# A change to a kernel

A Trainium2 kernel in raw Bass. Each change is traced through the code before it is run; then its result is given, and at the end why.

## The inputs

From the reference program:

~~~python
kernel_name = 'mk_flamingo_gated_d2_seqx_r8_b63ef2'
~~~

The reference program's inputs, by name, type and shape:

~~~text
x: float32 [8, 256, 256]
ctx_2048: float32 [8, 64, 256]
g_xattn: float32 [2]
g_ffn: float32 [2]
L0_xattn_Wq: float32 [256, 256]
L0_xattn_Wg: float32 [256, 256]
L0_xattn_bg: float32 [256]
L0_xattn_Wkv: float32 [512, 256]
L0_xattn_Wo: float32 [256, 256]
L0_ffn_router_w: float32 [8, 256]
L0_ffn_w_gate: float32 [8, 256, 176]
L0_ffn_w_up: float32 [8, 256, 176]
L0_ffn_w_down: float32 [8, 176, 256]
L0_ffn_sw_gate: float32 [256, 704]
L0_ffn_sw_up: float32 [256, 704]
L0_ffn_sw_down: float32 [704, 256]
L0_ffn_shared_gate_w: float32 [256]
L1_xattn_Wq: float32 [256, 256]
L1_xattn_bq: float32 [256]
L1_xattn_Wkv: float32 [256, 512]
L1_xattn_bkv: float32 [512]
L1_xattn_Wp: float32 [256, 256]
L1_xattn_bp: float32 [256]
L1_ffn_router_w: float32 [16, 256]
L1_ffn_gate_w: float32 [16, 176, 256]
L1_ffn_up_w: float32 [16, 176, 256]
L1_ffn_down_w: float32 [16, 256, 176]
L1_ffn_shared_gate_w: float32 [704, 256]
L1_ffn_shared_up_w: float32 [704, 256]
L1_ffn_shared_down_w: float32 [256, 704]
L1_ffn_se_gate_w: float32 [1, 256]
~~~

## The kernel

This version passes the check below. Parts that the changes do not touch are left out, as marked.

~~~python
import math
from contextlib import ExitStack
import concourse.bass as bass
from concourse import mybir
F32 = mybir.dt.float32
F16 = mybir.dt.float16
I16 = mybir.dt.int16
I32 = mybir.dt.int32
U32 = mybir.dt.uint32
ACT = mybir.ActivationFunctionType
ALU = mybir.AluOpType
AX = mybir.AxisListType.X
P = 128
D = 256
# ... lines 15 to 26 left out
def gated_flamingo(nc, a, out):
# ... lines 28 to 50 left out
    with ExitStack() as ctx:
# ... lines 52 to 55 left out
        PS = ctx.enter_context(nc.psum_tensor("PS", [P, 8, 512], F32))
# ... lines 57 to 158 left out
                fn(0, s)
            if rounds > 0:
                with eng.Fori(0, rounds) as i:
                    for s in range(unroll):
                        fn(i * unroll, lead + s)
            for s in range(lead + rounds * unroll, total):
                fn(0, s)
        def at_least(eng, s, base, n):
            if isinstance(base, int) and base + n <= 0:
                return
            assert isinstance(base, int) or n > 0, "a wait on a register's value has to be positive"
            if isinstance(s, Count):
                s, n = s.sem, n + s.start
            if isinstance(base, int):
                if base + n > 0:
                    eng.wait_ge(s, base + n)
            else:
                eng.wait_ge(s, base + n)
        def meet(eng, n):
            eng.drain().then_inc(phase, 1)
            eng.wait_ge(phase, 3 * n)
        brow32 = xnf[0:LO_ROW + 1, 0:3, :]
        brow_hi = xnf[0:LO_ROW + 1, 4:6, :].rearrange("p t d -> p (t d)").bitcast(F16)[:, 0:3 * D].rearrange("p (n d) -> p n d", d=D)
        w0f, w1f, ctxf = reg32[:, 0:2560], reg32[:, 2560:4608], reg32[:, 4608:5632]
        w0v = w0f.rearrange("p (c n) -> p c n", c=C)
        W0_PARTS = (slice(2 * D, 4 * D), slice(0, 2 * D), slice(4 * D, 5 * D))
        w1v = w1f.rearrange("p (c n) -> p c n", c=C)
        rwf = [reg32[:, 5632:5632 + C * 9], reg32[:, 5664:5664 + C * 17]]
        def inside(base, s, lo, hi):
            return not isinstance(base, int) or lo <= base + s < hi
        def bc(ap, n):
            return ap.unsqueeze(len(ap.shape)).broadcast_to(list(ap.shape) + [n])
        kv_ps = sem("kv_ps"); kv_parts = sem("kv_parts"); kv_k = sem("kv_k"); kv_kh = sem("kv_kh")
        kv_kl = sem("kv_kl"); sum_ps = sem("sum_ps"); sum_f = sem("sum_f"); sum_hi = sem("sum_hi")
        nm_ready = sem("nm_ready"); rows_ready = sem("rows_ready")
        a_xn = sem("a_xn"); a_xT = sem("a_xT"); a_xh = sem("a_xh"); a_xl = sem("a_xl"); a_qg = sem("a_qg")
        a_act = sem("a_act"); a_phi = sem("a_phi"); a_phih = sem("a_phih"); a_phil = sem("a_phil")
        a_nd = sem("a_nd"); a_og = sem("a_og"); a_ogT = sem("a_ogT"); a_ogh = sem("a_ogh")
        a_ogl = sem("a_ogl"); a_out = sem("a_out"); a_x = sem("a_x")
        la_e, la_r, la_phi, la_att, la_og = (low32[:, i] for i in range(5))
        la_t = (low32[:, 5], low32[:, 6])
        la_z = sm[:, 0:2, :]
        la_x = [(wkh[:, 2 * u], wkh[:, 2 * u + 1]) for u in range(2)]
        la_ph, la_pl, la_oh, la_ol = (wkh[:, 4 + i] for i in range(4))
        def stats(*tiles):
            nc.vector.drain()
            for n, t in enumerate(tiles):
                nc.vector.bn_stats(bst[:, n, :], x_sb[:, t, :])
            nc.vector.drain()
            for n, t in enumerate(tiles):
                nc.vector.bn_aggr(mv[:, t, :], bst[:, n, :])
        def stats_end(first, end):
            nc.vector.drain()
            nc.vector.tensor_scalar(ve[:, first:end], mv[:, first:end, 1], LN_EPS, None, ALU.add).then_inc(stats_ready, 1)
        EARLY = LATE = 4
        ADD_STEPS = (3, 3, 5, 5, 9, 9, 10, 11, 11, 12, 14, 14, 15, 15, 16, 16)
        PAIRS_LEAD, LAST_PAIRS = 2, NT + 3
        STATS_STEPS = {4: (0, 1), 6: (2, 3), 10: (4, 5)}
        def mm3(out_, lhs, rhs, more=False, begun=False):
            for c in range(C):
                for n, (i, j) in enumerate(HL):
                    last = nc.tensor.matmul(out_, lhs(i, c), rhs(j, c), start=(c == 0 and n == 0 and not begun),
                                            stop=(c == C - 1 and n == 2 and not more))
            return last
        def bias_rows(out_, rows, skip=False):
            return nc.tensor.matmul(out_, ones_h[:, :], rows, start=False, stop=True, skip_group_check=skip)
        KSH = SFULL + 1
        BLK = T // 512
        NSH = BLK * KSH
        HALF = KSH
        HR = 4
        def both(name, *first):
            s = sem(name)
            return Count(s, 0), Count(s, first[0])
        r_xn = both("r_xn", NT // 2)
        r_xT = both("r_xT", NT // 2)
        r_xh = both("r_xh", NT // 2)
        r_xl = both("r_xl", NT // 2)
        r_lg = both("r_lg", NT // 2)
        r_lgc = both("r_lgc", NT // 2)
# ... lines 239 to 245 stand in the diff
            return next(i + 1 for i, end in enumerate(NM_ENDS[l]) if 2 * j < end)
        r_shift = both("r_shift", 1)
        r_exp = both("r_exp", 1)
        r_sel = both("r_sel", 1)
        r_wd = both("r_wd", 1)
        r_count = both("r_count", 1)
        r_past = both("r_past", 1)
        r_texp = both("r_texp", 1)
        r_slots = both("r_slots", 1)
        r_rows = both("r_rows", TOPK[0])
        r_list = both("r_list", 1)
        r_numbers = both("r_numbers", 1)
        r_ids = both("r_ids", 1)
        r_place = both("r_place", 1)
        r_tiles = both("r_tiles", 1)
        stored = both("stored", 16 * (NT // 2))
        wstored = both("wstored", 32)
        s_gu = both("s_gu", NSH)
        s_silu = both("s_silu", NSH)
        s_h = both("s_h", NSH)
        s_hh = both("s_hh", NSH)
        s_hl = both("s_hl", NSH)
        s_d = both("s_d", NSH)
        s_accr = both("s_accr", BLK)
        e_xT = both("e_xT", NG[0])
        e_xh = both("e_xh", NG[0])
        e_xl = both("e_xl", NG[0])
        e_gu = both("e_gu", NG[0])
        e_silu = both("e_silu", NG[0])
        e_h = both("e_h", NG[0])
        e_hT = both("e_hT", NG[0])
        e_hh = both("e_hh", NG[0])
        e_hl = both("e_hl", NG[0])
        e_d = both("e_d", NG[0])
        e_y = both("e_y", NG[0])
        XR = (4, 8)
        CR = 4
        e_ld = list(zip(*(both(f"e_ld{u}", 32 * len(range(u, NG[0], XR[0])) if u < XR[0] else 0) for u in range(XR[1]))))
        e_st = list(zip(*(both(f"e_st{u}", 16 * len(range(u, NG[0], 2))) for u in range(2))))
        c_ld, pair_ld = (list(w) for w in zip(*(both(f"c_ld{r}", 16 * TOPK[0] * NT // CR) for r in range(CR))))
        pair_ld += [Count(sem(f"pair_ld{m}"), 0) for m in range(CR, 2 * CR)]
        PAIR_SEMS = len(pair_ld)
        c_used = both("c_used", NT)
        xnf_flat = xnf[:, :, :].rearrange("p t d -> p (t d)")
        wqp32 = wqp[:, :, :, :].rearrange("p h c n -> p (h c n)").bitcast(F32)
        xg = [[w[:, 2 * PK[l] * u:2 * PK[l] * (u + 1)].rearrange("p (r d) -> p r d", d=PK[l]) for w, places in
               ((xnf_flat, min(XR[l], NT * D // (2 * PK[l]))), (wqp32, 1)) for u in range(places)][:XR[l]] for l in range(2)]
        onehot_r = xnf_flat.bitcast(F16).rearrange("p (k r t) -> p k r t", k=4, t=NT)
        onehot_c = [w0_as_f32.bitcast(F16)[:, 0:TOPK[l] * NT * NS[l]].rearrange("p (k j t) -> p k j t", k=TOPK[l], t=NT)
                    for l in range(2)]
        numbers = [w.rearrange("p (r t) -> p r t", t=NT) for w in
                   (region[:, half - 5120:half - 5120 + P * NT], ctxT[:, :, :, :].rearrange("p h c n -> p (h c n)"))]
        yb = [w0_as_f32[:, 512 * u:512 * (u + 1)] for u in range(2)]
        expert_of = [w0_as_f32[:, 1024:1024 + NS[l] * E[l]].rearrange("p (j e) -> p j e", e=E[l]) for l in range(2)]
        FIRST_ROWS = EXP_COLS // 2 - 7 * 4 * D
        yr = [reg32[:, first:first + 4 * D].rearrange("p (t k d) -> p t k d", k=TOPK[0], d=D)
              for first in (*range(FIRST_ROWS, EXP_COLS // 2, 4 * D), half // 2)]
        GU_PLACES = E[1] * 4 * EG // 2 // D
        first_place = [*range(0, 2 * NT, 2), *range(GU_PLACES, GU_PLACES + 2 * NT - 2, 2), 2 * NT]
        y_pair = [reg32[:, n * D:(n + 2) * D].rearrange("p (t d) -> p t d", d=D) for n in first_place]
        past_ready = sem("past_ready")
        table_zeroed = sem("table_zeroed")
        wv = [sm[:, 12 + u, 0:2] for u in range(2)]
        wtmp = [bst2[:, u, :, :] for u in range(2)]
        def token_rows(ap, t, n, cols):
            r = t * P + (P if t >= NT // 2 else 0)
            return ap[r:r + n * P, cols].rearrange("(n p) d -> p n d", p=P)
        CHOICES = 1
        FRONT_FROM = (0, 1)
        LIST_STEP = tuple(CHOICES + k + 4 for k in TOPK)
        FIRST_STEPS = tuple(max(HALF + 2, n + 1) for n in LIST_STEP)
        def route_turn(pe, l, k):
            j = PAIR_ORDER[l][k]
            at_least(pe, r_xn[l], 0, k + 1)
            at_least(pe, r_xd[l], 0, k + 1)
            at_least(pe, r_xl[l], 0, k - 1)
            for c in range(C):
                for i in range(2):
                    last = nc.tensor.transpose(PS[:, TURN_BANKS[l][k % 2], c * TB + i * P:c * TB + (i + 1) * P],
                                               xnf[:, 2 * j + i, c * P:(c + 1) * P], idf[:, :])
# ... lines 326 to 366 left out
        def route_high(act, l, k):
            j = PAIR_ORDER[l][k]
            at_least(act, r_xT[l], 0, k + 1)
            nc.scalar.activation(xnT[:, 0, :, j * TB:(j + 1) * TB],
                                 PS[:, TURN_BANKS[l][k % 2], :].rearrange("p (c n) -> p c n", c=C), ACT.Copy).then_inc(r_xh[l].sem, 1)
# ... lines 372 to 390 left out
        def route_low(dve, l, k):
            j = PAIR_ORDER[l][k]
            at_least(dve, r_xh[l], 0, k + 1)
            nc.vector.tensor_tensor(xnT[:, 1, :, j * TB:(j + 1) * TB],
                                    PS[:, TURN_BANKS[l][k % 2], :].rearrange("p (c n) -> p c n", c=C),
# ... lines 396 to 659 left out
        def ffn_pe(pe, l):
# ... lines 661 to 731 left out
            for s in range(HALF, NSH + 2):
                if s < NSH:
                    shared_gate_up(pe, l, s)
                if l == 0 and s == NSH + 1:
                    pe.wait_ge(p_kpad, 1)
                    at_least(pe, s_h[0], 0, NSH)
                    for n in range(AHEAD):
# ... lines 739 to 792 left out
        def ffn_dve(dve, l):
# ... lines 794 to 831 left out
                                               ALU.mult, ALU.mult).then_inc(s_h[l].sem, 1)
            def shared_low(s):
                u, r = s % 2, (P if s % KSH < SFULL else SREM)
                at_least(dve, s_hh[l], 0, s + 1)
                at_least(dve, s_d[l], 0, s + 1 - HR)
                low = wkh[:, HR + s % HR, :] if r == P else wkh[SREM:2 * SREM, s % HR, :]
                nc.vector.tensor_tensor(low, wk1[0:r, 2 + u, :], wkh[0:r, s % HR, :],
                                        ALU.subtract).then_inc(s_hl[l].sem, 1)
            for s in range(max(HALF + 3, FIRST_STEPS[l])):
                if s == HALF + 2:
                    shared_out(0)
                route_part_dve(dve, l, s)
                if s < HALF:
                    shared_product(s)
                if 1 <= s < HALF + 1:
                    shared_low(s - 1)
            def low_x(base, s):
                at_least(dve, e_xh[l], base, s + 1)
                nc.vector.tensor_tensor(wkh[:, 2 * (s % 2) + 1, :], PS[:, 4 + s % 2, :], wkh[:, 2 * (s % 2), :],
                                        ALU.subtract).then_inc(e_xl[l].sem, 1)
                j = slice(2 * (base + s), 2 * (base + s) + 2) if isinstance(base, int) else bass.ds(base * 2 + 2 * s, 2)
                v = s % 2
                nc.vector.tensor_tensor(wtmp[v][:, :, 0:n_], xg[l][s % XR[l]][:, :, D:D + n_], expert_of[l][:, j, :], ALU.mult)
                dve.drain()
                nc.vector.tensor_reduce(wv[v], wtmp[v][:, :, 0:n_], AX, ALU.add)
                dve.drain()
            def group(base, s):
                u = s % 2
                if inside(base, s, 0, NG[l] - 1):
                    low_x(base, s + 1)
                if inside(base, s, 0, NG[l]):
                    at_least(dve, e_silu[l], base, s + 1)
                    for n in range(2):
                        last = nc.vector.scalar_tensor_tensor(wk1[:, 2 + u, n * EI:(n + 1) * EI], PS[:, 2 * u + n, EI:EG],
                                                              wv[u][:, n:n + 1], wk1[:, u, n * EI:(n + 1) * EI],
                                                              ALU.mult, ALU.mult)
                    last.then_inc(e_h[l].sem, 1)
                if inside(base, s, 1, NG[l] + 1):
                    at_least(dve, e_hh[l], base, s)
                    nc.vector.tensor_tensor(wkh[:, 7 - 2 * u, 0:2 * P], PS[:, 6, 0:2 * P], wkh[:, 6 - 2 * u, 0:2 * P],
                                            ALU.subtract)
                    nc.vector.tensor_tensor(wkh[LOW_AT:LOW_AT + EREM, 6 - 2 * u, 2 * P:4 * P], PS[0:EREM, 6, 2 * P:4 * P],
                                            wkh[0:EREM, 6 - 2 * u, 2 * P:4 * P], ALU.subtract).then_inc(e_hl[l].sem, 1)
                if inside(base, s, 2, NG[l] + 2):
                    at_least(dve, e_d[l], base, s - 1)
                    at_least(dve, e_st[l][u], base * 8, 16 * ((s - 2) // 2))
                    nc.vector.tensor_copy(yb[u], PS[:, 7, :]).then_inc(e_y[l].sem, 1)
            nc.vector.memset(wkh[LOW_AT - 32:LOW_AT, 4::2, 2 * P:4 * P], 0.0)
            dve.drain()
            low_x(0, 0)
            steps(dve, NG[l] + 2, XR[l], XR[l], 3, group)
            for s in range(HALF, NSH + 3):
                i = s - HALF
                if i >= KSH + 2 and (s - 2) % KSH == 0:
                    shared_out((s - 2) // KSH - 1)
                if s < NSH:
                    shared_product(s)
                if l == 0:
                    ahead_dve(dve, i)
                if HALF + 1 <= s < NSH + 1:
                    shared_low(s - 1)
                if l == 0 and s == NSH + 1:
                    for n in range(AHEAD):
                        maxima(dve, n)
                for n in range(NT):
                    if l == 0 and i == ADD_STEPS[n]:
                        combine(n // 2, n % 2)
                if l == 1 and i <= LAST_PAIRS:
                    combine_pairs(i)
                if l == 0 and i in STATS_STEPS:
                    stats(*STATS_STEPS[i])
                    if EARLY - 1 in STATS_STEPS[i]:
                        stats_end(0, EARLY)
        p_v = sem("p_v"); p_vq = sem("p_vq"); p_vT = sem("p_vT"); p_sv = sem("p_sv"); p_wh = sem("p_wh")
        p_k = sem("p_k"); p_kq = sem("p_kq"); p_kT = sem("p_kT"); p_kd = sem("p_kd"); p_kpad = sem("p_kpad"); p_kf = sem("p_kf"); p_ks = sem("p_ks")
        q_xn = sem("q_xn"); q_xT = sem("q_xT"); q_xh = sem("q_xh"); q_xl = sem("q_xl"); q_ps = sem("q_ps")
        q_frac = sem("q_frac"); q_int = sem("q_int"); q_T = sem("q_T"); q_ready = sem("q_ready")
        h_qk = sem("h_qk"); h_max = sem("h_max"); h_exp = sem("h_exp")
        h_pT = [sem(f"h_pT{u}") for u in range(4)]; h_pv = sem("h_pv")
        o_norm = sem("o_norm"); o_T = sem("o_T"); o_hi = sem("o_hi"); o_lo = sem("o_lo"); o_y = sem("o_y"); o_x = sem("o_x")
# ... lines 912 to 918 stand in the diff
                eng.wait_ge(h_pT[n % 4], 16 * (n // 4 + 1))
        GROUPS = NT // 2
        GSTEPS = 2 * PAIRS
        q_row = q_t = xn32[:, 0:2 * D]
        q_hl = xn32[:, 4 * D:6 * D].bitcast(F16).rearrange("p (h n) -> p h n", h=2)
        small = slotv
        q_ic = xn32[:, 8 * D:16 * D].bitcast(F16).rearrange("p (t n) -> p t n", t=2)[:, :, 0:4 * D]
        q_i = q_ic.rearrange("p t (h i d) -> p t h i d", i=4, d=HD)
        o_n = [xn32[:, 2 * D:4 * D], wk1[:, 3, :]]
        q_s = small[:, 2:4, :]
        o_sum = [small[:, 6 + u] for u in range(2)]
        h_nb = [small[:, 10 + u, 0:2] for u in range(3)]
        h_any = [wk1[:, u // 2, u % 2 * (CTX // 2):(u % 2 + 1) * (CTX // 2)].bitcast(F16) for u in range(6)]
        q_iT = [w.bitcast(F16).rearrange("p (g n) -> p g n", n=P) for w in
                (*(xnf[:, 12 + 2 * u:14 + 2 * u, :].rearrange("p t d -> p (t d)") for u in range(2)), xn32[:, 10 * D:12 * D])]
        h_h = [xnf[:, 2 * u:2 * u + 2, :].rearrange("p t d -> p (t d)").bitcast(F16) for u in range(4)] + \
            [wkh[:, 2 * u:2 * u + 2].rearrange("p a b -> p (a b)") for u in range(4)]
        h_p, h_T = h_h[0::2], h_h[1::2]
        h_count = [p_.bitcast(I16) for p_ in h_p]
        k_store = xnf[:, 4:12, :].rearrange("p t d -> p (t d)").bitcast(F16)
        k_rows = [k_store[:, 8 * P * t:8 * P * (t + 1)] for t in range(KT)]
        kf = xnf[:, 12:16, :].rearrange("p t d -> p (t d)")
        def values_pe_products(pe):
            pe.wait_ge(lo_done, 5)
            for m in range(C):
                last = mm3(PS[:, 6 + m, :], lambda i, c: wkv[:, i, c, D + m * P:D + (m + 1) * P],
                           lambda j, c: ctxT[:, j, c, :])
            last.then_inc(p_v, 1)
        v_bank = PS[:, 7, :].bitcast(F16).rearrange("p (m t n) -> p m t n", m=C, t=KT)
        v_rows = [wk1[:, m, 0:CTX // 2].bitcast(F16) for m in range(C)]
        vf = [xnf[:, 8 + 2 * m:10 + 2 * m, :].rearrange("p r d -> p (r d)") for m in range(C)]
        def values_pe_transposes(pe):
            pe.wait_ge(p_vq, 1)
            for m in range(C):
                for t in range(KT):
                    last = nc.tensor.transpose(v_bank[:, m, t], v_rows[m][:, t * P:(t + 1) * P], idh[:, :])
            last.then_inc(p_vT, 1)
        def values_act_weights(act):
            act.wait_ge(p_sv, 1)
            for c in range(C):
                last = nc.scalar.activation(wqp[:, 0, c, D:2 * D], w1v[:, c, 3 * D:4 * D], ACT.Copy,
                                            scale=svw[:, c:c + 1])
            last.then_inc(p_wh, 1)
        def values_act_copies(act):
            act.wait_ge(p_vT, 1)
            for l in range(2):
                act.wait_ge(zeroed[l], 16)
            for m in range(C):
                nc.scalar.activation(Vi[:, :, m * P:(m + 1) * P], v_bank[:, m], ACT.Copy)
        def values_dve_scales(dve):
            dve.wait_ge(p_v, 1)
            for m in range(C):
                nc.vector.tensor_scalar(vf[m], PS[:, 6 + m, :], 1 / SW, bv[:, m:m + 1], ALU.mult, ALU.add)
            dve.drain()
            for m in range(C):
                nc.vector.tensor_reduce(sv[:, m:m + 1], vf[m], AX, ALU.max, apply_absolute_value=True)
            dve.drain()
            nc.vector.tensor_scalar(sv[:, :], sv[:, :], 1 / 127.0, 1e-8, ALU.mult, ALU.max)
            dve.drain()
            nc.vector.tensor_scalar(svw[:, :], sv[:, :], SW * 128.0, None, ALU.mult).then_inc(p_sv, 1)
            nc.vector.reciprocal(sm[:, 7, 0:C], sv[:, :])
        def values_dve_integers(dve):
            dve.drain()
            for m in range(C):
                nc.vector.tensor_scalar(vf[m], vf[m], sm[:, 7, m:m + 1], MAGIC, ALU.mult, ALU.add)
            dve.drain()
            for m in range(C):
                last = nc.vector.tensor_scalar(v_rows[m], vf[m], -MAGIC, None, ALU.add)
            last.then_inc(p_vq, 1)
        def values_dve_weights(dve):
            dve.wait_ge(p_wh, 1)
            for c in range(C):
                nc.vector.scalar_tensor_tensor(wqp[:, 1, c, D:2 * D], w1v[:, c, 3 * D:4 * D], svw[:, c:c + 1],
                                               wqp[:, 0, c, D:2 * D], ALU.mult, ALU.subtract)
        def keys_pe_products(pe, j):
            if j > 0:
                pe.wait_ge(p_kf, j)
            for t in (2 * j, 2 * j + 1):
                bank = PS[:, 7, t % 2 * D:(t % 2 + 1) * D]
                for c in range(C):
                    for n, (i, h) in enumerate(HL):
                        nc.tensor.matmul(bank, ctxT[:, i, c, t * P:(t + 1) * P], wkv[:, h, c, 0:D],
                                         start=(t % 2 == 0 and c == 0 and n == 0), stop=False, skip_group_check=True)
                last = bias_rows(bank, brow[:, BK, :], skip=True)
            last.then_inc(p_k, 1)
        def keys_act_rows(act, j):
            act.wait_ge(p_k, j + 1)
            nc.scalar.activation(kf[:, 2 * j * D:2 * (j + 1) * D], PS[:, 7, :], ACT.Copy).then_inc(p_kf, 1)
        def keys_dve_scales(dve, j):
            s_, r_ = sm[:, 8 + 2 * j:10 + 2 * j, :], sm[:, 4 + 2 * j:6 + 2 * j, :]
            dve.wait_ge(p_kf, j + 1)
            nc.vector.tensor_reduce(s_, kf[:, 2 * j * D:2 * (j + 1) * D].rearrange("p (t h d) -> p t h d", h=HEADS, d=HD),
                                    AX, ALU.max, apply_absolute_value=True)
            dve.drain()
            nc.vector.tensor_scalar(s_, s_, 1.0 / SW / 127.0, 1e-8, ALU.mult, ALU.max)
            dve.drain()
            nc.vector.reciprocal(r_, s_)
            dve.drain()
            nc.vector.tensor_scalar(r_, r_, 1.0 / SW, None, ALU.mult).then_inc(p_ks, 1)
        def keys_pe_transposes(pe, t):
            if t == 0:
                pe.wait_ge(p_kf, 2)
            else:
                pe.wait_ge(p_kd, t)
            pe.wait_ge(p_kq, t // 2 + 1)
            for g in range(PAIRS):
                last = nc.tensor.transpose(PS[:, 7, :].bitcast(F16)[:, g * P:(g + 1) * P],
                                           k_rows[t][:, g * P:(g + 1) * P], idh[:, :])
            last.then_inc(p_kT, 1)
        def keys_act(act, t):
            act.wait_ge(p_kT, t + 1)
            for i in range(2):
                last = nc.scalar.activation(kT[i][:, :, t * P:(t + 1) * P],
                                            PS[:, 7, i * 256:(i + 1) * 256].bitcast(F16)
                                            .rearrange("p (g n) -> p g n", n=P), ACT.Copy, scale=-1.0)
            last.then_inc(p_kd, 1)
        KEY_PARTS, KEYS_AT = 12, 3
        def keys_apart(act, n):
            def clear(w):
                w = w.rearrange("p g (a n) -> p (g a) n", n=P)
                r = w.shape[0]
                return nc.scalar.activation(w, ones_h[0:r, :].unsqueeze(1).broadcast_to([r, w.shape[1], P]), ACT.Copy, scale=0.0)
            if n == 0:
                at_least(act, p_kd, 0, KT)
                for u in range(2):
                    at_least(act, e_st[0][u], 0, 16 * len(range(u, NG[0], 2)))
            g = 2 * (n % 4)
            even = kT[g // 4][:, g % 4:g % 4 + 2, :]
            if n < 4:
                last = nc.scalar.activation(kT_odd[P // 2:P, g:g + 2, :], even[P // 2:P], ACT.Copy)
            elif n < 8:
                last = clear(kT_odd[0:P // 2, g:g + 2, :])
            else:
                last = clear(even[P // 2:P])
            if n == KEY_PARTS - 1:
                last.then_inc(p_kpad, 1)
        def deviations_dve(dve, n, first, end):
# ... lines 1056 to 1063 stand in the diff
            at_least(pe, q_ready, 0, 2 * G)
            for n in range(4):
                last = nc.tensor.transpose(q_bank[:, n * P:(n + 1) * P], q_row[:, n * P:(n + 1) * P], idf[:, :])
            last.then_inc(q_xT, 1)
        def query_products(pe, G, j):
            at_least(pe, q_xl, 0, G + 1)
            out_ = q_bank[:, j * D:(j + 1) * D]
            mm3(out_, lambda i, c: q_hl[:, i, (2 * j + c) * P:(2 * j + c + 1) * P],
                lambda i, c: wqp[:, i, c, 0:D], more=True)
            last = bias_rows(out_, brow[:, BQ, :])
            if j == 1:
# ... lines 1075 to 1080 stand in the diff
                last = nc.tensor.transpose(q_bank.bitcast(F16)[:, g * P:(g + 1) * P],
                                           q_ic[:, t % 2, g * P:(g + 1) * P], idh[:, :])
            last.then_inc(q_T, 1)
        def queries_act(act, G):
            at_least(act, q_xT, 0, G + 1)
            at_least(act, q_ps, 0, G)
            nc.scalar.activation(q_hl[:, 0, :], q_bank, ACT.Copy).then_inc(q_xh, 1)
        def query_copies(act, t):
            at_least(act, q_T, 0, t + 1)
            at_least(act, h_qk, 0, 2 * (t - 2) * PAIRS)
            nc.scalar.activation(q_iT[t % 3].rearrange("p g n -> p (g n)"), q_bank.bitcast(F16),
                                 ACT.Copy).then_inc(q_ready, 1)
        def queries_low(dve, G):
            at_least(dve, q_xh, 0, G + 1)
            at_least(dve, q_ps, 0, G)
            nc.vector.tensor_tensor(q_hl[:, 1, :], q_bank, q_hl[:, 0, :], ALU.subtract).then_inc(q_xl, 1)
        q4 = q_bank.rearrange(heads2, h=HEADS, d=HD)
        def query_largest(dve, G):
            at_least(dve, q_ps, 0, G + 1)
            at_least(dve, q_int, 0, 2 * G)
            nc.vector.tensor_reduce(q_s, q4, AX, ALU.max, apply_absolute_value=True)
        def query_scales(dve, G):
            dve.drain()
            nc.vector.tensor_scalar(q_s, q_s, 0.25 / SW / 127.0, 1e-8, ALU.mult, ALU.max)
            dve.drain()
            nc.vector.reciprocal(small[:, 0:2, :], q_s)
        def query_fractions(dve, G):
            dve.drain()
            nc.vector.tensor_tensor(q_t.rearrange(heads2, h=HEADS, d=HD), q4, bc(small[:, 0:2, :], HD),
                                    ALU.mult).then_inc(q_frac, 1)
        def ahead_pe(pe, i):
            if i == 9:
                at_least(pe, e_y[0], 0, NG[0])
                queries_pe(pe, 0)
            if i == 11:
                for j in range(2):
                    query_products(pe, 0, j)
            if i in (14, 16):
                query_transposes(pe, i // 2 - 7)
        def ahead_act(act, i):
            if i == 9:
                queries_act(act, 0)
            if i in (14, 16):
                query_copies(act, i // 2 - 7)
            if KEYS_AT <= i < KEYS_AT + KEY_PARTS:
                keys_apart(act, i - KEYS_AT)
        def ahead_dve(dve, i):
            if i == 8:
                deviations_dve(dve, 3, 0, EARLY)
            if i == 7:
                nc.vector.memset(q_i[:, :, :, 3, :], 0.0)
            if i == 10:
                queries_low(dve, 0)
            if i == 12:
# ... lines 1135 to 1143 stand in the diff
            o = s // GSTEPS - 1
            return o if s % GSTEPS == j and o >= 0 else None
        def logits(pe, s):
            t, pair = s // PAIRS, s % PAIRS
            if pair == 0:
                at_least(pe, q_ready, 0, t + 1)
            for h in range(2):
# ... lines 1151 to 1164 stand in the diff
                        last = nc.tensor.matmul(w_bank[t % 2][:, head * HD:(head + 1) * HD],
                                                h_T[s % 4][:, (h * KT + k) * P:(h * KT + k + 1) * P],
                                                Vi[:, k, head * HD:(head + 1) * HD], start=(k == 0), stop=(k == KT - 1))
# ... lines 1168 to 1174 stand in the diff
            def project(o, j):
                at_least(pe, o_lo, 0, o + 1)
                out_ = o_bank[:, j * D:(j + 1) * D]
                mm3(out_, lambda i, c: o_hl[:, i, (2 * j + c) * P:(2 * j + c + 1) * P],
                    lambda i, c: wqp[:, i, c, D:2 * D], more=True)
                last = bias_rows(out_, brow[:, BP, :])
                if j == 1:
                    last.then_inc(o_y, 1)
            at_least(pe, s_accr[0], 0, BLK)
# ... lines 1184 to 1191 stand in the diff
                for j in range(2):
                    G = query_step(s, PRODUCTS + j)
                    if G is not None:
                        query_products(pe, G, j)
                    G = query_step(s, BACK + 2 * j)
                    if G is not None:
                        query_transposes(pe, 2 * G + j)
                o = output_step(s, 5)
                if o is not None:
                    output_transposes(o)
                for j in range(2):
                    o = output_step(s, 8 + j)
                    if o is not None:
                        project(o, j)
            for k in range(BEHIND):
                weighted(NQ - BEHIND + k)
                if k < 3:
                    route_turn(pe, 1, k)
                if 1 <= k:
                    route_logits(pe, 1, k - 1)
            last_ = GROUPS - 1
            output_transposes(last_)
            route_turn(pe, 1, 3)
            route_turn(pe, 1, 4)
            project(last_, 0)
            project(last_, 1)
            route_logits(pe, 1, 3)
            route_turn(pe, 1, 5)
            route_logits(pe, 1, 4)
            route_turn(pe, 1, 6)
            pe.wait_ge(shared_ready[1], 1)
            shared_gate_up(pe, 1, 0)
            route_turn(pe, 1, 7)
            for k in range(5, NT // 2):
                route_logits(pe, 1, k)
        def attn1_act(act):
            def exponentials(s):
                u, pair, v = s % 3, s % PAIRS, (s // PAIRS) % 2
                wait_transposed(act, s - 4)
                if s == AHEAD:
                    at_least(act, s_hl[0], 0, NSH)
                    at_least(act, s_d[0], 0, NSH)
                for h in range(2):
                    head = 2 * pair + h
                    at_least(act, h_max, 0, 2 * s + h + 1)
                    nc.scalar.activation(h_count[s % 4][:, h * CTX:(h + 1) * CTX], PS[:, (2 * s + h) % LB, :], ACT.Exp, scale=-1.0, bias=h_nb[u][:, h:h + 1],
                                         accum_out=o_sum[v][:, head:head + 1]).then_inc(h_exp, 1)
            def output_high(o):
                at_least(act, o_T, 0, o + 1)
                at_least(act, o_y, 0, o)
                nc.scalar.activation(o_hl[:, 0, :], o_bank, ACT.Copy, scale=FRAC).then_inc(o_hi, 1)
            for s in range(NQ):
                t, pair = s // PAIRS, s % PAIRS
                exponentials(s)
                G = query_step(s, HIGH_Q)
                if G is not None:
                    queries_act(act, G)
                for j in range(2):
                    G = query_step(s, COPIES + 2 * j)
                    if G is not None:
                        query_copies(act, 2 * G + j)
                o = output_step(s, 6)
                if o is not None:
                    output_high(o)
            route_even(act, 1, 0)
            route_even(act, 1, 1)
            route_high(act, 1, 0)
            route_even(act, 1, 2)
            route_high(act, 1, 1)
            at_least(act, h_pv, 0, NQ)
            route_even(act, 1, 3)
            route_high(act, 1, 2)
            route_even(act, 1, 4)
            output_high(GROUPS - 1)
            route_high(act, 1, 3)
            route_even(act, 1, 5)
            route_high(act, 1, 4)
            route_even(act, 1, 6)
            route_high(act, 1, 5)
            route_high(act, 1, 6)
            route_even(act, 1, 7)
            route_high(act, 1, 7)
        def maxima(dve, s):
            at_least(dve, h_exp, 0, 2 * (s - 3) + 2)
            for h in range(2):
                at_least(dve, h_qk, 0, 2 * s + h + 1)
                nc.vector.tensor_scalar(h_any[(2 * s + h) % 6], PS[:, (2 * s + h) % LB, :], LEVELS, None, ALU.add, ALU.min,
                                        accum_out=h_nb[s % 3][:, h:h + 1]).then_inc(h_max, 1)
        def attn1_dve(dve):
            def normalised(t):
                at_least(dve, h_pv, 0, (t + 1) * PAIRS)
# ... lines 1283 to 1285 left out
                nc.vector.tensor_tensor(o_n[t // 2 % 2][:, t % 2 * D:(t % 2 + 1) * D].rearrange("p (h d) -> p h d", d=HD),
                                        w_bank[t % 2].rearrange("p (h d) -> p h d", d=HD), bc(small[:, 4], HD),
                                        ALU.mult).then_inc(o_norm, 1)
            def output_low(o):
                at_least(dve, o_hi, 0, o + 1)
                at_least(dve, o_y, 0, o)
                nc.vector.scalar_tensor_tensor(o_hl[:, 1, :], o_bank, FRAC, o_hl[:, 0, :],
                                               ALU.mult, ALU.subtract).then_inc(o_lo, 1)
            def update(o):
                at_least(dve, o_y, 0, o + 1)
                xt = x_sb[:, 2 * o:2 * o + 2, :].rearrange("p t d -> p (t d)")
                nc.vector.scalar_tensor_tensor(xt, o_bank, tgw[:, 1:2], xt, ALU.mult, ALU.add).then_inc(o_x, 1)
            for s in range(NQ):
                t, pair = s // PAIRS, s % PAIRS
                if s >= AHEAD:
# ... lines 1301 to 1314 left out
                if pair == BEHIND + 1 and 1 <= t <= NT:
                    normalised(t - 1)
                G = query_step(s, LOW_Q)
                if G is not None:
                    queries_low(dve, G)
                G = query_step(s, LARGEST)
                if G is not None:
                    query_largest(dve, G)
                G = query_step(s, SCALES)
                if G is not None:
                    query_scales(dve, G)
                G = query_step(s, FRACTIONS)
# ... lines 1327 to 1355 left out
            output_low(GROUPS - 1)
# ... lines 1357 to 1362 left out
            update(GROUPS - 1)
# ... lines 1364 to 1426 left out
        def split_turn(s):
            free = [r for r in range(NQ) if all(query_step(r, j) is None for j in (ROWS, *range(PARTS, PARTS + 4)))]
# ... lines 1429 to 1569 left out
        def query_integers(pl, t):
# ... lines 1571 to 1573 left out
            at_least(pl, q_frac, 0, t // 2 + 1)
# ... lines 1575 to 1606 left out
        def attn1_pool(pl, inverse_deviation):
            for s in range(NQ):
# ... lines 1609 to 1617 left out
                G = query_step(s, ROWS)
# ... lines 1619 to 1625 left out
                for j in range(2):
                    G = query_step(s, PARTS + 2 * j)
                    if G is not None:
                        query_integers(pl, 2 * G + j)
                    G = query_step(s, PARTS + 1 + 2 * j)
# ... lines 1631 to 2048 left out
~~~

## The check

Each version is built for the chip and then run in the instruction-level simulator with its race detector on. The run must end, and the outputs must be finite and agree with the reference within bounds. A version can fail by a data race, a semaphore race, a deadlock, NaN or inf, wrong values, a read of memory that it has not written, or a refusal by the build. The simulator fills memory that was never written with NaN and refuses most reads of bytes that still belong to an earlier tile.

## Change 1, to the kernel above

~~~diff
--- before.py
+++ after.py
@@ -239,7 +239,7 @@
         r_xd = both("r_xd", NT // 2)
         r_nm = both("r_nm", 1)
         PAIR_ORDER = (tuple(range(NT // 2)), (4, 5, 6, 0, 1, 2, 3, 7))
-        TURN_BANKS = ((0, 1), (4, 7))
+        TURN_BANKS = ((0, 1), (4, 5))
         NM_ENDS = ((NT,), (NT - 4, NT - 2, NT))
         NM_STEP = HEADS * (NT // 2 - 1) - 1
         def scale_of(l, j):
@@ -912,7 +912,7 @@
         PAIRS = HEADS // 2
         NQ = NT * PAIRS
         LATE_STEPS = (20, 36)
-        AHEAD, BEHIND, LB = 2, 4, 5
+        AHEAD, BEHIND, LB = 2, 4, 6
         STEPS = NQ + 2 * PAIRS
         def wait_transposed(eng, n):
             if n >= 0:
@@ -1056,8 +1056,8 @@
             dve.wait_ge(rstd_ready, n)
             nc.vector.scalar_tensor_tensor(nmr[:, first:end], mv[:, first:end, 0], -1.0, rstd[:, first:end],
                                            ALU.mult, ALU.mult).then_inc(nm_ready, 1)
-        o_bank, q_bank = PS[:, 5, :], PS[:, 7, :]
-        w_bank = PS[:, 6, 0:D], PS[:, 5, 0:D]
+        o_bank = q_bank = PS[:, 7, :]
+        w_bank = PS[:, 6, 0:D], PS[:, 6, D:2 * D]
         heads2 = "p (t h d) -> p t h d"
         def queries_pe(pe, G):
             at_least(pe, q_xn, 0, G + 1)
@@ -1075,6 +1075,7 @@
                 last.then_inc(q_ps, 1)
         def query_transposes(pe, t):
             at_least(pe, q_int, 0, t + 1)
+            at_least(pe, o_x, 0, t // 2 - 1)
             if t % 2:
                 at_least(pe, q_ready, 0, t)
             for g in range(PAIRS):
@@ -1135,9 +1136,9 @@
                 query_largest(dve, 0)
                 query_scales(dve, 0)
                 query_fractions(dve, 0)
-        ROWS, TO_PE, HIGH_Q, LOW_Q, PRODUCTS, LARGEST, SCALES, FRACTIONS, PARTS, BACK, COPIES = 0, 0, 2, 4, 4, 7, 8, 9, 11, 12, 13
+        ROWS, TO_PE, HIGH_Q, LOW_Q, PRODUCTS, LARGEST, SCALES, FRACTIONS, PARTS, BACK, COPIES = 0, 0, 1, 3, 3, 6, 6, 7, 9, 12, 13
         def chain_start(G):
-            return max((GSTEPS - 1) * (G - 1), GSTEPS * (G - 1) - 3)
+            return max((GSTEPS - 1) * (G - 1), GSTEPS * (G - 1) - 2)
         def query_step(s, job):
             return next((G for G in range(1, GROUPS) if chain_start(G) + job == s), None)
         def output_step(s, j):
@@ -1151,14 +1152,16 @@
                 at_least(pe, h_exp, 0, 2 * s + h + 1 - LB)
                 keys = kT_odd[:, pair, :] if h else kT[pair // 4][:, pair % 4, :]
                 nc.tensor.matmul(PS[:, (2 * s + h) % LB, :], q_iT[t % 3][:, pair, :], keys, start=True, stop=True).then_inc(h_qk, 1)
+        def weighted_at(w):
+            if w > 0 and w % PAIRS == 0:
+                return ()
+            return (w - 1, w) if w > 1 and w % PAIRS == 1 else (w,) if w >= 0 else ()
         def attn1_pe(pe):
             def weighted(s):
                 t, pair = s // PAIRS, s % PAIRS
                 wait_transposed(pe, s)
                 if pair == 0:
-                    at_least(pe, o_norm, 0, t - 1)
-                    if t % 2:
-                        at_least(pe, o_x, 0, t // 2)
+                    at_least(pe, o_norm, 0, t)
                 for h in range(2):
                     head = 2 * pair + h
                     for k in range(KT):
@@ -1168,7 +1171,7 @@
                 last.then_inc(h_pv, 1)
             def output_transposes(o):
                 at_least(pe, o_norm, 0, 2 * o + 2)
-                at_least(pe, o_x, 0, o)
+                at_least(pe, q_frac, 0, min(o + 3, GROUPS))
                 for n in range(4):
                     last = nc.tensor.transpose(o_bank[:, n * P:(n + 1) * P], o_n[o % 2][:, n * P:(n + 1) * P], idf[:, :])
                 last.then_inc(o_T, 1)
@@ -1184,8 +1187,8 @@
             for s in range(NQ):
                 if s + AHEAD < NQ:
                     logits(pe, s + AHEAD)
-                if s >= BEHIND:
-                    weighted(s - BEHIND)
+                for w in weighted_at(s - BEHIND):
+                    weighted(w)
                 G = query_step(s, TO_PE)
                 if G is not None:
                     queries_pe(pe, G)
~~~

### Trace

1. The hunks, in order.
   - `TURN_BANKS` for layer 1 goes from (4, 7) to (4, 5).
   - `LB` goes from 5 to 6, so logits use banks 0 to 5.
   - `o_bank` and `q_bank` both become bank 7. `w_bank` becomes the two halves of bank 6.
   - `query_transposes` gains a wait on `o_x`.
   - Job offsets move earlier, and `chain_start` uses -2 instead of -3.
   - `weighted_at` delays the first pair of each tile but the first by one step.
   - `weighted` waits `o_norm >= t` and loses its `o_x` wait.
   - `output_transposes` waits on `q_frac` instead of `o_x`.
   - The PE loop runs over `weighted_at(s - BEHIND)`.

2. Constants. The 16 entries of `ADD_STEPS` give NT = 16 and GROUPS = 8. `k_rows` is 8*P wide, so PAIRS = 8, NQ = 128 and GSTEPS = 16. `chain_start` for G = 1..7 gives 0, 15, 30, 46, 62, 78, 94.

3. Does `weighted_at` keep every index once and in order? w = 0 gives (0,) and w = 1 gives (1,). w = 8 gives () and w = 9 gives (8, 9). w = 120 gives () and w = 121 gives (120, 121). The loop ends at w = 123, and the tail does 124 to 127. None is lost or doubled.

4. Is a logits bank overwritten too early? Index i = 2s+h waits `h_exp >= i + 1 - 6`, so the exponential of i-6 has finished. That exponential waited on `h_max`, so the DVE read is done too. `logits(2)` is i = 4, 5 in banks 4, 5, with thresholds -1 and 0, hence no wait. Bank 5 is newly written this early. `at_least(pe, s_accr[0], 0, BLK)` stands ahead of it, and its name and count say that every shared block has been read. The expert readers of `PS[:, 4 + s % 2]` are older still. The shared bank assignment itself is left out.

5. Bank 6: can PE write one half while DVE reads the other? Different columns of one bank still collide, as the Trainium skill's PSUM page says. `weighted(8t)` waits `o_norm >= t`, so `normalised(t-1)` has finished. `normalised(t)` waits `h_pv >= 8(t+1)`, and the next tile's first matmul waits `o_norm >= t+1`. Reads and writes alternate strictly. `start=(k == 0)` clears bits across the bank, but each head's KT matmuls finish before the next head begins, and the other half needs no further accumulation.

6. Does that wait stop progress? For t = 2, PE step 21 runs `weighted(16)` and needs `o_norm >= 2`. DVE does `normalised(1)` at s = 21 (pair 5), needing `h_pv >= 16`; `weighted(15)` was issued at PE step 19. The maxima of step 21 need logits from PE step 19. The delay also holds `h_T[0]`, but `weighted(17)` needs transposed rows 17, whose slot was freed by `weighted(13)`. The exponential that would need slot 0 again is much later. No cycle appears.

7. Bank 7, query to output. `output_transposes(o)` waits `q_frac >= min(o+3, 8)`.
   - o = 0 is at PE step 21. Group 2's fractions are at 15+7 = 22 on DVE. Can DVE reach 22? Its maxima need `logits(22)`, issued at PE step 20, and exponentials through 19. The products of group 2 were issued at 18 and 19. It can.
   - o = 1 at 37 needs G = 3 at 30+7 = 37. o = 2 at 53 needs G = 4 at 46+7 = 53. o = 5 at 101 needs G = 7 at 101.
   The fractions are the last bank reader before the integers, so bank 7 is free. Earlier copies of group o+1 were covered by `queries_pe(o+2)` waiting `q_ready >= 2G`.

8. o = 6 at step 117 has no following query group. Is the ACT copy of t = 15 finished? It stands at ACT step 94+15 = 109. PE step 117 first issues `logits(119)`, which waits `h_exp >= 234`, thus exponentials through step 116. These follow the copy on ACT, whose queue is strict FIFO. Closed by that wait.

9. Bank 7, output to query. `query_transposes(2G)` waits `o_x >= G-1`, so `update(G-2)` has read the bank. G = 2 at step 27 needs `update(0)`, whose projection is at 24 and 25. G = 3 at 42 needs output 1, projected at 40 and 41. G = 4 at 58 needs output 2, projected at 56 and 57. The DVE step of `update` is left out. Even at offset 12, step 60, its maxima would need `logits(60)`, issued at the top of PE step 58. `queries_pe(G)` then follows transposes that already waited for `update(G-3)`, the last output started.

10. Output to output: `output_transposes(7)` lost its `o_x` wait. `update(6)` belongs to the steps after 121. `normalised(15)` needs `h_pv >= 128`, produced after PE's loop, so it lies after the DVE loop. `o_norm >= 16` therefore comes behind `update(6)` on DVE's FIFO. Inside output o, ACT waits `o_T`, DVE waits `o_hi`, and PE projection waits `o_lo`; no query job lands between offsets 5 and 9 after the fractions.

11. Query offsets. HIGH at c+1 follows PE at c. LOW at c+3 feeds products at c+3 and c+4. LARGEST and SCALES share c+6, and the code calls largest first, then a drain. `q_int >= 2G` protects `q_t`. Integers at c+9 and c+11 precede BACK at c+12 and c+14. Copies of 2G come at 28, 43 and 59, while the logits needing them are issued at 30, 46 and 62. G = 3 starts at 30 with G = 2's last copy at ACT step 30: HIGH is at 31, so ACT does not wait on PE first. `split_turn` still finds 128 - 35 free steps; its waits are left out.

12. Layer 1 turns. Logits 125 last used banks 4 and 5 (250 % 6 = 4, 251 % 6 = 5). `route_turn(1, 0)` waits `r_xn` and `r_xd`; ACT's `route_even` follows all exponentials, though the line that increments is left out. Later turns wait `r_xl >= k-1`, covering both readers of the bank. The final projection is in bank 7, now disjoint from 4 and 5. `update(7)` precedes the normalising of pair 7, last in `PAIR_ORDER`.

13. Tail: `route_logits` runs among weighted 124 to 127, whose bank is now 6 instead of 5. The bank of `route_logits` is left out, so this remains open and is not counted as a fault.

14. Weighing: no printed line yields a collision or cycle. The riskiest new access is `output_transposes` into the shared bank 7, closed by `at_least(pe, q_frac, 0, min(o + 3, GROUPS))` with `at_least(pe, o_x, 0, t // 2 - 1)` for the way back. The forecast is a pass, with a data race in an unseen bank as the main alternative.

Verdict before the run: it passes the check (chance of passing: 77 in 100).

### Result

The version passed the check.

## Why change 1 passed

A near version failed with a data race:

~~~text
PsumBankConflict: PSUM bank conflict (core 0): Activation READ(PS) and the earlier PE WRITE(PS) both use PSUM bank 7, partitions 0-31, and nothing orders them: the earlier instruction is PE instruction #3792 and engine Activation is only synchronized with PE instructions through #3788.
Prior Instruction I-12510 :  PE Matmult out=[dt.float32@PS_set+3968:[[4096, 128], [1, 128]]] in=[dt.float32@sb_idf_set:[[128, 128], [1, 128]], dt.float32@sb_xnf_set+384:[[4096, 128], [1, 128]]] start_tensor_calc=True stop_tensor_calc=True is_transpose=True tile_size=(128, 128) tile_position=(0, 0)  update:S[r_xT]++1
[cut]
~~~

From that version to this one:

~~~diff
--- before.py
+++ after.py
@@ -240,5 +240,5 @@
         r_nm = both("r_nm", 1)
         PAIR_ORDER = (tuple(range(NT // 2)), (4, 5, 6, 0, 1, 2, 3, 7))
-        TURN_BANKS = ((0, 1), (4, 7))
+        TURN_BANKS = ((0, 1), (4, 5))
         NM_ENDS = ((NT,), (NT - 4, NT - 2, NT))
         NM_STEP = HEADS * (NT // 2 - 1) - 1
~~~

Merging the output projection into bank 7 (`o_bank = q_bank = PS[:, 7, :]`) could most easily have broken at the layer boundary. There the tail of `attn1_pe` issues `output_transposes(last_)` and directly after it `route_turn(pe, 1, 3)`. That turn has k = 3, so it writes `TURN_BANKS[1][1]`. Its waits `r_xn`, `r_xd` and `r_xl >= 2` say nothing about `o_hi`, `o_lo` or `o_x`. With `(4, 5)` it writes bank 5, while `output_high(GROUPS - 1)` and `output_low(GROUPS - 1)` read bank 7.

The near version keeps `(4, 7)`. Its message names a PE transpose at PS+3968, which is 7*512 + 384, from xnf+384. That is j = 0, i = 1, c = 1, and `PAIR_ORDER[1][3]` is 0, so the writer is the last of the four transposes of turn 3, #3792. Activation is synchronized through #3788, four instructions earlier. That is likely the last transpose of `output_transposes(last_)`, which increments `o_T`, and the reader is likely `output_high(GROUPS - 1)`. The turn fills all 512 columns, so it would also overwrite the projection's input.

In the kernel before the change `(4, 7)` was safe here because `o_bank` was bank 5. The rule that two engines must not share a bank and quadrant unordered comes from the message and the PSUM skill page. The chip was not run.

The trace in hindsight. The forecast was right. Step 12 decided it: the turns use banks 4 and 5, disjoint from bank 7. It spoke of the final projection and did not point out that `route_turn(pe, 1, 3)` follows `output_transposes(last_)` with no ordering wait.

Step 6 is false in "The exponential that would need slot 0 again is much later". The next use is `exponentials(20)`, since 20 % 4 = 0, one step before PE step 21. It writes `h_p[0]` and waits for the transposition of 16, not for `weighted(16)`.

Step 10's "no query job lands between offsets 5 and 9 after the fractions" is true only of jobs that use bank 7. `query_integers` for G = 3 runs at step 30+9 = 39, offset 7 of output 1, but it runs on the Pool engine, which cannot access PSUM.

Steps 4, 9, 10, 12 and 13 leaned on left-out lines: what `s_accr` covers, the place of `update`, the `r_xn` increments and the bank of `route_logits`. The pass leaves no reported fault there in the simulator.

To carry over. When two PSUM roles are merged into one bank, list every other user of that bank, including the next phase's first writes issued in the tail. For each, check for a wait on the last reader or a different bank.
